# A change to a kernel

A Trainium2 kernel in raw Bass. Each change is traced through the code before it is run; then its result is given, and at the end why.

## The inputs

The reference program's inputs, by name, type and shape:

~~~text
x: float32 [16, 256, 512]
ctx_1024: float32 [16, 256, 256]
fside_BxSx2_0: float32 [16, 256, 2]
g_xattn: float32 [1]
g_ffn: float32 [1]
L0_xattn_Wq: float32 [512, 512]
L0_xattn_Wkv: float32 [256, 1024]
L0_xattn_Wout: float32 [512, 512]
L0_xattn_bout: float32 [512]
L0_ffn_gate_w: float32 [512, 8]
L0_ffn_up_w: float32 [512, 2048]
L0_ffn_down_w: float32 [2048, 512]
L0_ffn_expert_weight: float32 [512, 512]
L0_ffn_ln_gamma: float32 [512]
L0_ffn_ln_beta: float32 [512]
~~~

## The kernel

This version passes the check below. Parts that the changes do not touch are left out, as marked.

~~~python
from contextlib import ExitStack
import numpy as np
import concourse.bass as bass
from concourse import mybir
from concourse.alu_op_type import AluOpType as ALU
F32 = mybir.dt.float32
F32R = mybir.dt.float32r
ACT = mybir.ActivationFunctionType
AX = mybir.AxisListType
P = 128
B, S, D = 16, 256, 512
CD = 256
NH, HD = 32, 16
# ... lines 14 to 16 left out
POS = 2
HALF = HD // POS // 2
ANG = POS * HALF
TT = S // P
KC = D // P
CC = CD // P
NT = B * TT
STEPS = NH // 2
GROUPS = NH // 4
SCALE = 1.0 / float(np.sqrt(HD))
MC = INTER // P
BLK = 512
NB = B * S // BLK
UT = BLK // P
INC = 16
Q_PARTS = (0, 1, 0)
K_PARTS = (0, 0, 1)
ROWS_A = 3 * HD
# ... lines 35 to 55 stand in the diff
    return not isinstance(b, int) or 0 <= b < B
def flamingo_gated(nc, x, ctxT, posT, g_x, g_f, wq, wkv, wout, bout, gate, up, down, wexp, gamma, beta, out):
    xt_d = x.rearrange("b (t p) d -> (b t) p d", p=P)
    out_d = out.rearrange("b (t p) d -> (b t) p d", p=P)
    ctx_d = ctxT.rearrange("b (c p) s -> b p c s", p=P)
    qk_d = [[[nc.dram_tensor(f"{x}T_{'hl'[part]}_{par}", [D, S], F32, kind="Internal").ap() for part in range(2)]
             for x in "qk"] for par in range(2)]
    x1_d = nc.dram_tensor("x1_scratch", [NT, P, D], F32, kind="Internal").ap()
    with ExitStack() as stack:
# ... lines 65 to 71 left out
        pP = bank("pP", [P, 512])
        pM = bank("pM", [P, 512])
        pT = bank("pT", [P, 512])
        acc = [pA[:, 0, :], pA[:, 1, :], pB[:, 0, :], pB[:, 1, :]]
        pU = [pO[:, :], pP[:, :]]
        pE = pM[:, :]
        pX = pT[:, :]
# ... lines 79 to 89 left out
        def sb1(name, shape, dt=F32):
            return first.enter_context(nc.sbuf_tensor(name, shape, dt))
        wq_s = [sb1(f"wq{i}", [P, KC, D], F32R) for i in range(2)]
        wk_s = [sb1(f"wk{i}", [P, CC, D], F32R) for i in range(2)]
        wv_s = [sb1(f"wv{i}", [P, CC, D], F32R) for i in range(2)]
        wo_s = [sb1(f"wo{i}", [P, KC, D], F32R) for i in range(2)]
        st_q = [sb1(f"stq{i}", [P, STEPS, S], F32R) for i in range(2)]
        st_k = [sb1(f"stk{i}", [P, STEPS, S], F32R) for i in range(2)]
        qT = [sb1(f"qT{i}", [P, KC, S], F32R) for i in range(2)]
        kT = [sb1(f"kT{i}", [P, KC, S], F32R) for i in range(2)]
        probs = sb1("probs", [P, 4, 2, TT, S])
        v_s = [sb1(f"v{i}", [P, TT, NH, HD + 1]) for i in range(2)]
        ctx_raw = sb1("ctx_raw", [P, CC, S])
        ctx_s = [[sb1(f"ctx{i}{j}", [P, CC, S], F32R) for j in range(2)] for i in range(2)]
        xin = [sb1(f"xin{i}", [P, D]) for i in range(2)]
        xn = sb1("xn", [P, D])
        xnT = [sb1(f"xnT{i}", [P, KC, P], F32R) for i in range(2)]
        rot = {"Q": sb1("rot_q", [P, D]), "K": sb1("rot_k", [P, D])}
        rot2 = sb1("rot2", [P, D])
# ... lines 109 to 115 stand in the diff
        gbout = sb1("gbout", [P, D])
        mneg = [sb1(f"mneg{i}", [P, TT, NH]) for i in range(2)]
# ... lines 118 to 127 stand in the diff
            return second.enter_context(nc.sbuf_tensor(name, shape, dt))
        up_s = [sb2(f"up{i}", [P, KC, INTER], F32R) for i in range(2)]
        dn_s = [sb2(f"dn{i}", [P, MC, D], F32R) for i in range(2)]
        ex_s = [sb2(f"ex{i}", [P, KC, D], F32R) for i in range(2)]
        gt_s = [sb2(f"gt{i}", [P, KC, NEXP], F32R) for i in range(2)]
        gt_raw = sb2("gt_raw", [P, KC, NEXP])
        fT = [[sb2(f"fT{i}{j}", [P, KC, BLK], F32R) for j in range(2)] for i in range(2)]
        relu = [sb2(f"relu{i}", [P, BLK]) for i in range(2)]
        hid = [[sb2(f"hid{i}{j}", [P, BLK], F32R) for j in range(2)] for i in range(2)]
        fx = sb2("fx", [P, D])
        fres = sb2("fres", [P, D])
        y_s = sb2("y_s", [P, UT, D])
        g_gamma = sb2("g_gamma", [P, D])
        g_beta = sb2("g_beta", [P, D])
# ... lines 142 to 161 left out
        ctx_in = sem("ctx_in")
        ctx_split = sem("ctx_split")
# ... lines 164 to 168 left out
        p_done = sem("p_done")
# ... lines 170 to 176 left out
        m_done = sem("m_done")
# ... lines 178 to 183 left out
        av_taken = sem("av_taken")
        t_done = sem("t_done")
# ... lines 186 to 190 left out
        x1_made = sem("x1_made")
        x1_out = [sem(f"x1_out{t}") for t in range(2)]
# ... lines 193 to 218 left out
        for c in range(KC):
            chunks.append((wq[c * P:(c + 1) * P, :], wq_s, c))
        for c in range(CC):
            chunks.append((wkv[c * P:(c + 1) * P, 0:D], wk_s, c))
        for c in range(CC):
            chunks.append((wkv[c * P:(c + 1) * P, D:2 * D], wv_s, c))
        for c in range(KC):
            chunks.append((wout[c * P:(c + 1) * P, :], wo_s, c))
# ... lines 227 to 229 left out
        for m in range(MC):
            ffn_chunks += [("up", m), ("dn", m)]
            if m >= 7 and m < 7 + KC:
                ffn_chunks.append(("ex", m - 7))
        chunk_no = {key: W1 + k for k, key in enumerate(ffn_chunks)}
# ... lines 235 to 237 left out
        def ffn_chunk(key):
            kind, m = key
            if kind == "up":
                return up_d[:, :, m * P:(m + 1) * P], [w[:, :, m * P:(m + 1) * P] for w in up_s]
            if kind == "dn":
                return down[m * P:(m + 1) * P, :], [w[:, m, :] for w in dn_s]
            return wexp[m * P:(m + 1) * P, :], [w[:, m, :] for w in ex_s]
        def raw2(k, key):
            r = y_s[:, k % 4, :]
            return r.rearrange("p (c n) -> p c n", c=KC) if key[0] == "up" else r
# ... lines 248 to 262 stand in the diff
            sp.dma_start(g_ffn[:], g_f.partition_broadcast(P)).then_inc(small_in, INC)
            sp.dma_start(gbout[:], bout.partition_broadcast(P)).then_inc(small_in, INC)
            sp.dma_start(pos_s, posT).then_inc(small_in, INC)
            for k, (src, _, _) in enumerate(chunks):
# ... lines 267 to 273 stand in the diff
                        sp.wait_ge(xn_made, n - 1)
                    alone(sp)
                    sp.dma_start(xin[t][:], xt_d[n]).then_inc(x_in[t], INC)
                if some(b):
                    sp.wait_ge(ctx_split, 2 * b)
                alone(sp)
                sp.dma_start(ctx_raw[:], ctx_d[b]).then_inc(ctx_in, INC)
            def store_turned(b, par):
                sp.wait_ge(p_taken, len(PREP_JOBS) * (b + 1))
                alone(sp)
                if some(b - 1):
                    for half in range(2):
                        sp.wait_ge(st_in[half], INC * STACK_DMAS * (b - 1))
                        alone(sp)
                for dst, src in zip(qk_d[par], (qT, kT)):
                    for part in range(2):
                        sp.dma_start(dst[part].rearrange("(c p) s -> p c s", p=P),
                                     src[part][:].bitcast(F32)).then_inc(turned_out, INC)
            def load_stacks(b, par, half):
                sp.wait_ge(turned_out, 4 * INC * (b + 1))
                alone(sp)
                if some((b - 2) * STEPS + 8 * (half + 1)):
                    sp.wait_ge(b_done, (b - 2) * STEPS + 8 * (half + 1))
                for dst, src, parts in ((st_q[par], qk_d[par][0], Q_PARTS), (st_k[par], qk_d[par][1], K_PARTS)):
                    for r, part in enumerate(parts):
                        heads = src[part].rearrange("(l q d) s -> q d l s", q=2, d=HD)
                        for q in range(2):
                            row = 64 * q + HD * r
                            sp.dma_start(dst[row:row + HD, 8 * half:8 * half + 8, :].bitcast(F32),
                                         heads[q, :, 8 * half:8 * half + 8, :]).then_inc(st_in[half], INC)
            def load_max(b, par, half):
                sp.wait_ge(m_taken, len(MID_JOBS) * b + MID_JOBS.index(f"m{half}") + 1)
                for part in range(2):
                    for q in range(2):
                        row = 64 * q + ROWS_A + part
                        sp.dma_start(st_q[par][row:row + 1, 8 * half:8 * half + 8, :].bitcast(F32),
# ... lines 310 to 319 stand in the diff
                        if some(bt):
# ... lines 321 to 342 stand in the diff
            sp.dma_start(g_beta[:], beta.partition_broadcast(P)).then_inc(f_small, INC)
            sp.dma_start(gt_raw[:], gate.rearrange("(c p) e -> p c e", p=P)).then_inc(f_small, INC)
            def load_fx(n):
                if some(n):
                    sp.wait_ge(x_done, x_job(n - 1) + 1)
                alone(sp)
                sp.dma_start(fx[:], x1_d[n]).then_inc(fx_in, INC)
# ... lines 350 to 359 left out
            def next_fx(j, u):
                sp.wait_ge(x_done, (UT + 2) * (j + 1) + u if u else (UT + 2) * j + UT)
                alone(sp)
                sp.dma_start(fx[:], x1_d[(j + 1) * UT + u]).then_inc(fx_in, INC)
            def fblock(j, first_block=False, last=False):
                if not first_block:
                    for u in range(UT):
                        n = (j - 1) * UT + u
                        sp.dma_start(fres[:], x1_d[n]).then_inc(fres_in, INC)
                        sp.wait_ge(out_made, n + 1)
                        alone(sp)
                        sp.dma_start(out_d[n], y_s[:, u, :]).then_inc(out_out[u], INC)
                if first_block:
                    for m in range(MC):
                        if m + 2 in X_AT:
                            next_fx(j, X_AT.index(m + 2))
# ... lines 376 to 381 left out
            with sp.Fori(0, (NB - 2) // 2) as trip:
                fblock(2 * trip + 1)
                fblock(2 * trip + 2)
# ... lines 385 to 389 left out
        def _(pool):
            nc.gpsimd.memset(ident[:], 0.0).then_inc(ident_made, 1)
            nc.gpsimd.memset(neg_half[:], -0.5)
            for i in range(2):
                last = nc.gpsimd.memset(v_s[i][:, :, :, HD:HD + 1], 1.0)
# ... lines 395 to 398 left out
            def inv_std(count):
                pool.wait_ge(mv_made, count)
                if some(count - 1):
                    pool.wait_ge(rstd_made, count - 1)
                alone(pool)
                nc.gpsimd.tensor_scalar_add(var_eps[:], meanvar[:, 1:2], EPS).then_inc(ve_made, 1)
                pool.wait_ge(ve_made, count)
                nc.gpsimd.tensor_tensor(rstd[:], var_eps[:], neg_half[:], ALU.pow).then_inc(rstd_made, 1)
            def rope_sum(b, name):
                r = ROPES.index(name)
# ... lines 409 to 426 stand in the diff
                    for t in range(TT):
# ... lines 428 to 437 stand in the diff
                n = j * UT + u
                ffn_inv_std(count)
                y = y_s[:, u, :]
                pool.wait_ge(z_made, n + 1)
# ... lines 442 to 458 left out
            with pool.Fori(0, (NB - 2) // 2) as trip:
                fblock(2 * trip + 1)
                fblock(2 * trip + 2)
# ... lines 462 to 465 left out
        def _(act):
            act.wait_ge(setup, 8)
            nc.scalar.activation(sin_a, ang.rearrange("p n a j -> p n (a j)"), ACT.Sin).then_inc(trig, 1)
            nc.scalar.activation(cos_a, turns.rearrange("p n a j -> p n (a j)"), ACT.Sin).then_inc(trig, 1)
# ... lines 470 to 472 left out
            for k, (_, dst, c) in enumerate(chunks):
                act.wait_ge(w_raw[k % 4], INC * (k // 4 + 1))
                nc.scalar.copy(dst[0][:, c, :], raw1[k % 4]).then_inc(w_hi, 1)
            def job(kind, name, i, par):
                if kind == "p":
                    b, par = i + 2, par % 2
                    if not within(b) or name not in PREP_SPLITS:
                        return
                    act.wait_ge(p_done, len(PREP_JOBS) * b + PREP_JOBS.index(name) + 1)
                    psum = pP[:, :].rearrange("p (c s) -> p c s", c=KC)
                    t = int(name[-1])
                    if name[0] == "X":
                        nc.scalar.copy(xnT[0][:], psum).then_inc(p_hi, 1)
                        return
                    if some(b):
                        act.wait_ge(turned_out, 4 * INC * b)
                    if name[0] == "q":
                        nc.scalar.mul(qT[0][:, :, t * P:(t + 1) * P], psum, SCALE).then_inc(p_hi, 1)
                    else:
                        nc.scalar.copy(kT[0][:, :, t * P:(t + 1) * P], psum).then_inc(p_hi, 1)
                elif kind in "mn":
                    b = i + 1 if kind == "m" else i
                    par = (par + 1) % 2 if kind == "m" else par % 2
                    if not within(b):
                        return
                    act.wait_ge(m_done, len(MID_JOBS) * b + MID_JOBS.index(name) + 1)
                    k = int(name[-1])
                    if name[0] == "V":
                        if some(b - 1):
                            act.wait_ge(av_done, GROUPS * (b - 1))
                        nc.scalar.copy(v_s[par][:, k, :, 0:HD],
                                       pM[:, :].rearrange("p (h e) -> p h e", h=NH)).then_inc(m_taken, 1)
                    else:
                        if some(2 * b + k):
# ... lines 507 to 527 stand in the diff
                        act.wait_ge(b_done, STEPS * i + s + 1)
                        if some(GROUPS * i + s // 2 - 1):
                            act.wait_ge(av_done, GROUPS * i + s // 2 - 1)
# ... lines 531 to 540 stand in the diff
            nc.scalar.copy(gt_s[0][:], gt_raw[:]).then_inc(gt_hi, 1)
            def split(key):
                k = chunk_no[key]
                act.wait_ge(w_raw[k % 4], INC * (k // 4 + 1))
                nc.scalar.copy(ffn_chunk(key)[1][0], raw2(k, key)).then_inc(w_hi, 1)
            def turned(j, par, u):
                act.wait_ge(x_done, (UT + 2) * j + u + 1)
                nc.scalar.copy(fT[par][0][:, :, u * P:(u + 1) * P],
                               pX.rearrange("p (c s) -> p c s", c=KC)).then_inc(x_hi, 1)
            def fblock(j, par, first_block=False, last=False):
                for m in range(MC):
                    a = MC * j + m
                    act.wait_ge(u_done, a + 1)
                    if some(a - 1):
# ... lines 555 to 557 left out
                    if some(a - 1):
# ... lines 559 to 563 left out
                    if not last and m in X_AT:
                        turned(j + 1, (par + 1) % 2, X_AT.index(m))
                    if m in E_AT:
                        u = E_AT.index(m)
# ... lines 568 to 571 left out
            def expert_out(j, par, u):
                act.wait_ge(e_done, UT * j + u + 1)
                act.wait_ge(route_made, j + 1)
                if isinstance(j, int) and j == 0:
# ... lines 576 to 585 left out
            with act.Fori(0, (NB - 2) // 2) as trip:
                fblock(2 * trip + 1, 1)
                fblock(2 * trip + 2, 0)
            fblock(NB - 1, 1, last=True)
        @block.tensor
        def _(pe):
            pe.wait_ge(ident_made, 2)
# ... lines 593 to 624 stand in the diff
                                       lambda w, c: wk_s[w][:, c, :], CC)
                    else:
# ... lines 627 to 633 stand in the diff
                    if not within(b):
                        return
                    pos = MID_JOBS.index(name)
                    k = int(name[-1])
                    if some(len(MID_JOBS) * b + pos):
                        pe.wait_ge(m_taken, len(MID_JOBS) * b + pos)
                    if name[0] == "V":
                        last = product(pM[:, :], lambda a, c: ctx_s[par][a][:, c, k * P:(k + 1) * P],
                                       lambda w, c: wv_s[w][:, c, :], CC)
                    else:
                        pe.wait_ge(max_done, STEPS * b + 8 * (k + 1))
                        for t in range(TT):
                            last = nc.tensor.transpose(pM[0:NH // 2, t * P:(t + 1) * P],
# ... lines 647 to 667 stand in the diff
                if some(STEPS * b + s):
                    pe.wait_ge(max_done, STEPS * b + s)
                for t in range(TT):
                    for q in range(2):
                        rows = slice(64 * q, 64 * q + ROWS_A)
# ... lines 673 to 675 left out
            def logits_b(b, par, s):
                if s % 8 == 0:
                    pe.wait_ge(m_in, 4 * INC * (2 * b + s // 8 + 1))
                if some(STEPS * b + s):
                    pe.wait_ge(exp_done, STEPS * b + s)
                for t in range(TT):
# ... lines 682 to 686 left out
            def times_v(b, par, g):
                pe.wait_ge(exp_done, STEPS * b + 2 * g + 2)
                if g == 0:
                    pe.wait_ge(m_taken, len(MID_JOBS) * b + V_DONE)
                if some(GROUPS * b + g):
                    pe.wait_ge(av_taken, GROUPS * b + g)
                for t in range(TT):
                    for j in range(4):
                        last = nc.tensor.matmul(pO[32 * j:32 * j + HD + 1, 0:S], v_s[par][:, t, 4 * g + j, :],
                                                probs[:, (2 * g + j // 2) % 4, j % 2, t, :],
                                                start=(t == 0), stop=(t == TT - 1))
                last.then_inc(av_done, 1)
            def iteration(i, par):
                for s in range(STEPS):
                    if within(i + 1):
                        logits_a(i + 1, (par + 1) % 2, s)
                    for item in SLOTS.get((s, 0), []):
                        job(item[0], item[2:], i, par)
                    if within(i):
                        if s >= 2 and s % 2 == 0:
                            times_v(i, par % 2, s // 2 - 1)
                        logits_b(i, par % 2, s)
                    for item in SLOTS.get((s, 1), []):
# ... lines 710 to 716 stand in the diff
                if some((UT + 2) * j + u):
                    pe.wait_ge(x_taken, (UT + 2) * j + u)
                turn(pX, lambda c: fx[:, c * P:(c + 1) * P]).then_inc(x_done, 1)
            def routing(j, par):
                pe.wait_ge(x_taken, (UT + 2) * j + UT)
                product(pX[0:NEXP, :], lambda a, c: gt_s[a][:, c, :], lambda w, c: fT[par][w][:, c, :],
                        KC).then_inc(x_done, 1)
            def routing_turned(j):
                pe.wait_ge(x_taken, (UT + 2) * j + UT + 1)
                alone(pe)
# ... lines 727 to 730 left out
            def hidden(j, par, m, first_block):
                a = MC * j + m
                if some(a - 1):
# ... lines 734 to 738 left out
                product(pU[m % 2], lambda x_, c: up_s[x_][:, c, m * P:(m + 1) * P],
                        lambda w, c: fT[par][w][:, c, :], KC).then_inc(u_done, 1)
            def shared(j, m, first_block):
                a = MC * j + m
                pe.wait_ge(hid_lo, a + 1)
                if m == 0 and some(UT * j):
# ... lines 745 to 747 left out
                for u in range(UT):
                    for k, (x_, w) in enumerate(PASSES):
# ... lines 750 to 752 left out
            def expert(j, par, u, first_block):
                if first_block:
                    pe.wait_ge(w_lo, chunk_no["ex", KC - 1] + 1)
                if some(UT * j + u):
                    pe.wait_ge(e_taken, UT * j + u)
                product(pE, lambda a, c: fT[par][a][:, c, u * P:(u + 1) * P], lambda w, c: ex_s[w][:, c, :],
                        KC).then_inc(e_done, 1)
            def fblock(j, par, first_block=False, last=False):
                for m in range(MC):
# ... lines 762 to 768 left out
                    if not last and m in X_AT:
                        turned(j + 1, X_AT.index(m))
                    if m in E_AT:
                        expert(j, par, E_AT.index(m), first_block)
# ... lines 773 to 777 left out
            with pe.Fori(0, (NB - 2) // 2) as trip:
                fblock(2 * trip + 1, 1)
                fblock(2 * trip + 2, 0)
            fblock(NB - 1, 1, last=True)
        @block.vector
        def _(dve):
# ... lines 784 to 789 left out
            for j in range(HALF):
                freq = float(np.float32(ROPE_BASE ** (-j / HALF)))
                last = nc.vector.tensor_scalar(ang[:, :, :, j], pos_s, freq, None, ALU.mult)
# ... lines 793 to 797 left out
            nc.vector.tensor_scalar(turns, ang, 1.0 / two_pi, round_to, ALU.mult, ALU.add).then_inc(setup, 1)
            dve.wait_ge(setup, 2)
            nc.vector.tensor_scalar(turns, turns, -round_to, None, ALU.add).then_inc(setup, 1)
            for k, part in enumerate((hi_pi, two_pi - hi_pi)):
                dve.wait_ge(setup, 3 + k)
                nc.vector.scalar_tensor_tensor(ang, turns, -part, ang, ALU.mult, ALU.add).then_inc(setup, 1)
            dve.wait_ge(setup, 5)
            pi = float(np.float32(3.1415925))
            nc.vector.tensor_scalar(ang, ang, pi, -pi, ALU.min, ALU.max).then_inc(setup, 1)
            dve.wait_ge(setup, 6)
            nc.vector.scalar_tensor_tensor(turns, ang, -1.0, ang, ALU.mult, ALU.min).then_inc(setup, 1)
            dve.wait_ge(setup, 7)
            nc.vector.tensor_scalar(turns, turns, float(np.pi) / 2, None, ALU.add).then_inc(setup, 1)
            dve.wait_ge(trig, 2)
            nc.vector.tensor_copy(cos_t[:, :, :, 0], cos_a)
            nc.vector.tensor_copy(cos_t[:, :, :, 1], cos_a)
            nc.vector.tensor_copy(sin_t[:, :, :, 1], sin_a)
            nc.vector.tensor_scalar(sin_t[:, :, :, 0], sin_a, -1.0, None, ALU.mult).then_inc(tables, 1)
            dve.wait_ge(gates_made, 2)
            nc.vector.tensor_scalar(gbout[:], gbout[:], g_att[:, 0:1], None, ALU.mult).then_inc(bias_made, 1)
            for k, (_, dst, c) in enumerate(chunks):
                dve.wait_ge(w_hi, k + 1)
                nc.vector.tensor_tensor(dst[1][:, c, :], raw1[k % 4], dst[0][:, c, :].bitcast(F32),
                                        ALU.subtract).then_inc(w_lo, 1)
            dve.wait_ge(tables, 1)
            def mean_var(src, count):
                if some(count - 1):
# ... lines 825 to 827 left out
                if some(count - 1):
                    dve.wait_ge(rstd_made, count - 1)
                alone(dve)
                nc.vector.bn_aggr(meanvar[:], stats[:]).then_inc(mv_made, 1)
            def normalise(dst, src, count):
                dve.wait_ge(rstd_made, count)
                return nc.vector.tensor_scalar(dst, src, meanvar[:, 0:1], rstd[:, 0:1], ALU.subtract, ALU.mult)
            def job(kind, name, i, par):
                if kind == "p":
                    b = i + 2
                    if not within(b):
                        return
                    pos = PREP_JOBS.index(name)
                    t = int(name[-1])
                    if name in PREP_SPLITS:
                        dve.wait_ge(p_hi, len(PREP_SPLITS) * b + PREP_SPLITS.index(name) + 1)
                        psum = pP[:, :].rearrange("p (c s) -> p c s", c=KC)
                        if name[0] == "X":
                            op = nc.vector.tensor_tensor(xnT[1][:], psum, xnT[0][:].bitcast(F32), ALU.subtract)
                        else:
                            src, scale = (qT, SCALE) if name[0] == "q" else (kT, 1.0)
                            cut = slice(t * P, (t + 1) * P)
                            op = nc.vector.scalar_tensor_tensor(src[1][:, :, cut], psum, scale,
                                                                src[0][:, :, cut].bitcast(F32),
                                                                ALU.mult, ALU.subtract)
                        op.then_inc(p_taken, 1)
                        return
                    dve.wait_ge(p_done, len(PREP_JOBS) * b + pos + 1)
                    n = TT * b + t
                    xv = pP[:, :].rearrange("p (h k two) -> p h k two", h=NH, two=2)
                    r = ROPES.index(name)
                    def table(a):
                        return a[:, bass.ds(n, 1), :, :].to_broadcast([P, NH, ANG, 2])
# ... lines 861 to 863 left out
                    if some(len(ROPES) * b + r):
                        dve.wait_ge(roped, len(ROPES) * b + r)
                    nc.vector.tensor_tensor(view(rot2), xv[:, :, :, ::-1], table(sin_t), ALU.mult).then_inc(p_taken, 1)
                elif kind in "mn":
                    b = i + 1 if kind == "m" else i
                    if not within(b) or name[0] == "V":
                        return
                    dve.wait_ge(m_hi, 2 * b + int(name[-1]) + 1)
# ... lines 872 to 878 stand in the diff
                    t = int(name[-1]) if name[0] != "a" or name[1] == "T" else int(name[1])
                    if name[:2] == "aT":
                        dve.wait_ge(t_hi, TT * b + t + 1)
                        nc.vector.tensor_tensor(aT[1][:], pT[:, :].rearrange("p (c s) -> p c s", c=KC),
                                                aT[0][:].bitcast(F32), ALU.subtract).then_inc(t_taken, 1)
                        return
                    dve.wait_ge(t_done, len(TAIL_JOBS) * b + pos + 1)
                    if name[0] == "O":
                        n = TT * b + t
                        dve.wait_ge(res_made, n + 1)
                        nc.vector.scalar_tensor_tensor(xres[t][:], pT[:, :], g_att[:, 0:1], xres[t][:],
                                                       ALU.mult, ALU.add).then_inc(x1_made, 1)
                        dve.wait_ge(x1_made, n + 1)
                        nc.vector.nop().then_inc(t_taken, 1)
# ... lines 893 to 916 stand in the diff
                        b = i + 1
                        dve.wait_ge(a_done, STEPS * b + s + 1)
                        nc.vector.tensor_reduce(
# ... lines 920 to 929 stand in the diff
            nc.vector.tensor_scalar(g_gamma[:], g_gamma[:], g_ffn[:, 0:1], None, ALU.mult).then_inc(gb_made, 1)
            nc.vector.tensor_scalar(g_beta[:], g_beta[:], g_ffn[:, 0:1], None, ALU.mult).then_inc(gb_made, 1)
            dve.wait_ge(gt_hi, 1)
            nc.vector.tensor_tensor(gt_s[1][:], gt_raw[:], gt_s[0][:].bitcast(F32), ALU.subtract).then_inc(gt_lo, 1)
            def split(key):
                k = chunk_no[key]
                dve.wait_ge(w_hi, k + 1)
                hi, lo = ffn_chunk(key)[1]
                nc.vector.tensor_tensor(lo, raw2(k, key), hi.bitcast(F32), ALU.subtract).then_inc(w_lo, 1)
            def norm_in(n, count):
                dve.wait_ge(fx_in, INC * (n + 1))
                mean_var(fx[:], NT + count)
                normalise(fx[:], fx[:], NT + count).then_inc(fxn_made, 1)
            def turned(j, par, u):
                dve.wait_ge(x_hi, UT * j + u + 1)
                cut = slice(u * P, (u + 1) * P)
                nc.vector.tensor_tensor(fT[par][1][:, :, cut], pX.rearrange("p (c s) -> p c s", c=KC),
                                        fT[par][0][:, :, cut].bitcast(F32), ALU.subtract).then_inc(x_taken, 1)
# ... lines 948 to 953 left out
            def norm_y(j, u, count):
                n = UT * j + u
                dve.wait_ge(y_made, n + 1)
                mean_var(y_s[:, u, :], NT + count)
                normalise(y_s[:, u, :], y_s[:, u, :], NT + count).then_inc(z_made, 1)
            def fblock(j, par, first_block=False, last=False):
# ... lines 960 to 962 left out
                for m in range(MC):
# ... lines 964 to 968 left out
                    nc.vector.tensor_tensor(hid[m % 2][1][:], r[:], hid[m % 2][0][:].bitcast(F32),
                                            ALU.subtract).then_inc(hid_lo, 1)
                    if m == 3:
# ... lines 972 to 975 left out
                        alone(dve)
# ... lines 977 to 984 left out
                    if not last and m + 1 in X_AT:
                        u = X_AT.index(m + 1)
                        norm_in(UT * (j + 1) + u, done + UT + u + 1)
                    if not last and m in X_AT:
                        turned(j + 1, (par + 1) % 2, X_AT.index(m))
# ... lines 990 to 998 left out
            with dve.Fori(0, (NB - 2) // 2) as trip:
                fblock(2 * trip + 1, 1)
                fblock(2 * trip + 2, 0)
# ... lines 1002 to 1007 left out
def kernel(**inputs):
    import concourse.bacc as bacc
    from concourse.bass_utils import run_bass_kernel_spmd
    a = {k: np.asarray(v) for k, v in inputs.items()}
    pos = a["fside_BxSx2_0"].reshape(NT, P, POS)
    arrays = {
        "x": a["x"],
        "ctxT": a["ctx_1024"].transpose(0, 2, 1),
        "posT": pos.transpose(1, 0, 2),
# ... lines 1017 to 1029 left out
    arrays = {k: np.ascontiguousarray(v) for k, v in arrays.items()}
    nc = bacc.Bacc("TRN2", target_bir_lowering=False, num_devices=1)
    args = [nc.dram_tensor(k, v.shape, mybir.dt.from_np(v.dtype), kind="ExternalInput").ap()
            for k, v in arrays.items()]
    out = nc.dram_tensor("out", (B, S, D), F32, kind="ExternalOutput").ap()
# ... lines 1035 to 1037 left out
~~~

## The check

Each version is built for the chip and then run in the instruction-level simulator with its race detector on. The run must end, and the outputs must be finite and agree with the reference within bounds. A version can fail by a data race, a semaphore race, a deadlock, NaN or inf, wrong values, a read of memory that it has not written, or a refusal by the build. The simulator fills memory that was never written with NaN and refuses most reads of bytes that still belong to an earlier tile. The race detector takes semaphore waits and drains, with what follows from them, as order. Queue order serves between TensorE's matmuls and transposes, except in the row-tile case below; on another engine it does not order a compute instruction's write after an earlier compute instruction's read, whatever the distance. It also counts as data races, when nothing orders them, two engines on one PSUM bank and 32-partition quadrant, reads included; two matmuls from different row tiles of one tiling mode into one bank and quadrant; and two Pool instructions in which different Q7 cores both read or both write the same 16 partitions, the cores being counted from each operand's start partition. A wait on an engine's compute instruction covers its earlier compute instructions. Most reads of SBUF or PSUM bytes last written under another tensor's name are refused, padding included.

## Change 1, to the kernel above

~~~diff
--- before.py
+++ after.py
@@ -35,21 +35,29 @@
 ROWS_B = ROWS_A + 2
 STACK_DMAS = 2 * len(Q_PARTS) * 2
 PASSES = ((0, 0), (1, 0), (0, 1))
-PREP_JOBS = ("X0", "Q0", "K0", "X1", "qT0", "Q1", "kT0", "K1", "qT1", "kT1")
-PREP_SPLITS = ("X0", "X1", "qT0", "kT0", "qT1", "kT1")
-ROPES = ("Q0", "K0", "Q1", "K1")
+PREP_JOBS = ("K0", "X0", "Q0", "kT0", "qT0", "X1", "Q1", "K1", "qT1", "kT1")
+PREP_SPLITS = tuple(job for job in PREP_JOBS if job[0] == "X" or job[1] == "T")
+ROPES = tuple(job for job in PREP_JOBS if job[0] in "QK")
 MID_JOBS = ("m0", "V0", "V1", "m1")
 V_DONE = MID_JOBS.index("V1") + 1
-TAIL_JOBS = ("a00", "a01", "aT0", "a10", "O0", "a11", "aT1", "O1")
+POOL_ORDER = (0, "K0", "Q0", 1, "Q1", "K1")
+TAIL_JOBS = ("a00", "a10", "a01", "a11", "aT0", "O0", "aT1", "O1")
+LN_AT = (0, 5)
+LATE = (0, 0, 0, 0, 0, 0, 0, 0, 0, 0, 0, 0, 0, 0, 0, 0)
 SLOTS = {
-    (0, 0): ["t:a00"], (0, 1): ["t:a01"], (1, 0): ["t:aT0"], (1, 1): ["t:a10", "n:m1"],
-    (2, 0): ["p:X0"], (3, 0): ["t:O0"], (3, 1): ["p:Q0"], (4, 0): ["t:a11"], (4, 1): ["p:K0"],
-    (5, 0): ["t:aT1"], (5, 1): ["p:X1"], (6, 0): ["p:qT0"], (6, 1): ["t:O1"], (7, 1): ["p:Q1"],
-    (8, 0): ["p:kT0"], (9, 0): ["p:K1"], (9, 1): ["m:m0"], (10, 0): ["m:V0"], (10, 1): ["p:qT1"],
-    (11, 0): ["p:kT1"], (12, 0): ["m:V1"],
+    (0, 1): ["p:K0"], (1, 0): ["t:a01"], (1, 1): ["p:X0"], (2, 0): ["t:a11"], (2, 1): ["p:Q0<"],
+    (3, 0): ["n:m1"], (3, 1): ["p:Q0"], (4, 0): ["t:aT0"], (4, 1): ["p:kT0"], (5, 0): ["p:qT0"],
+    (5, 1): ["t:O0<"], (6, 0): ["p:X1"], (6, 1): ["t:O0"], (7, 1): ["p:Q1<"], (8, 0): ["t:aT1"],
+    (8, 1): ["p:Q1"], (9, 0): ["m:m0"], (9, 1): ["p:K1"], (10, 0): ["p:qT1"], (10, 1): ["t:O1<"],
+    (11, 0): ["p:kT1"], (11, 1): ["t:O1"], (12, 1): ["m:V0"], (13, 0): ["h:a00"], (13, 1): ["m:V1"],
+    (14, 0): ["h:a10"],
 }
-for kind, jobs in (("p", PREP_JOBS), ("t", TAIL_JOBS), ("m", MID_JOBS[:-1]), ("n", MID_JOBS[-1:])):
-    assert [x[2:] for at in sorted(SLOTS) for x in SLOTS[at] if x[0] == kind] == list(jobs), kind
+def jobs_of(kinds):
+    return [(x[0], x[2:]) for at in sorted(SLOTS) for x in SLOTS[at] if x[0] in kinds and x[-1] != "<"]
+assert [x for _, x in jobs_of("p")] == list(PREP_JOBS)
+assert jobs_of("th") == [("t", x) for x in TAIL_JOBS[2:]] + [("h", x) for x in TAIL_JOBS[:2]]
+assert jobs_of("mn") == [("n", MID_JOBS[-1])] + [("m", x) for x in MID_JOBS[:-1]]
+CUT = [x[2:-1] for items in SLOTS.values() for x in items if x[-1] == "<"]
 def some(count):
     return not isinstance(count, int) or count > 0
 def within(b):
@@ -109,7 +117,7 @@
         cos_t = sb1("cos_t", [P, NT, ANG, 2])
         sin_t = sb1("sin_t", [P, NT, ANG, 2])
         av_s = sb1("av_s", [P, GROUPS, S])
-        attn = sb1("attn", [P, D])
+        attn = [sb1(f"attn{t}", [P, D]) for t in range(TT)]
         rden = sb1("rden", [P, NH // 2])
         aT = [sb1(f"aT{i}", [P, KC, P], F32R) for i in range(2)]
         xres = [sb1(f"xres{i}", [P, D]) for i in range(2)]
@@ -118,10 +126,10 @@
         mT = [sb1(f"mT{i}", [NH // 2, S], F32R) for i in range(2)]
         raw1 = [probs[:, k, :, :, :].rearrange("p a b s -> p (a b s)")[:, 0:D] for k in range(4)]
         pos_s = av_s[:, 0, 0:NT * POS].rearrange("p (n a) -> p n a", a=POS)
-        ang = av_s[:, 1, :].rearrange("p (n a j) -> p n a j", a=POS, j=HALF)
-        turns = av_s[:, 2, :].rearrange("p (n a j) -> p n a j", a=POS, j=HALF)
-        sin_a = av_s[:, 3, :].rearrange("p (n k) -> p n k", k=ANG)
-        cos_a = av_s[:, 4, :].rearrange("p (n k) -> p n k", k=ANG)
+        ang = av_s[:, 1, 0:NT * ANG].rearrange("p (n a j) -> p n a j", a=POS, j=HALF)
+        turns = av_s[:, 2, 0:NT * ANG].rearrange("p (n a j) -> p n a j", a=POS, j=HALF)
+        sin_a = av_s[:, 3, 0:NT * ANG].rearrange("p (n k) -> p n k", k=ANG)
+        cos_a = av_s[:, 4, 0:NT * ANG].rearrange("p (n k) -> p n k", k=ANG)
         first.close()
         second = ExitStack()
         def sb2(name, shape, dt=F32):
@@ -248,15 +256,14 @@
         def alone(eng):
             eng.sem_inc(passed, 1)
         block = stack.enter_context(nc.Block())
-        def phase1(eng, iteration, prologue):
-            for i in prologue:
+        def phase1(eng, iteration, ahead=0):
+            for i in range(-2, 2):
                 iteration(i, i)
-            with eng.Fori(0, (B - 4) // 2) as trip:
+            with eng.Fori(0, (B - 4) // 2 - ahead) as trip:
                 iteration(2 * trip + 2, 0)
                 iteration(2 * trip + 3, 1)
-            for i in range(B - 2, B + 1):
+            for i in range(B - 2 - 2 * ahead, B + 1):
                 iteration(i, i)
-        PRO = (-2, -1, 0, 1)
         @block.sync
         def _(sp):
             sp.dma_start(g_att[:], g_x.partition_broadcast(P)).then_inc(small_in, INC)
@@ -267,7 +274,7 @@
                 if k >= 4:
                     sp.wait_ge(w_lo, k - 3)
                 sp.dma_start(raw1[k % 4], src).then_inc(w_raw[k % 4], INC)
-            def load_x(b, par):
+            def load_x(b):
                 for t in range(TT):
                     n = b * TT + t
                     if some(n - 1):
@@ -310,10 +317,15 @@
                                      mT[part][q:NH // 2:2, :].bitcast(F32)).then_inc(m_in, INC)
             def iteration(i, par):
                 b2, b1, bt = i + 2, i + 1, i - 1
+                def store_x1(t):
+                    n = bt * TT + t
+                    sp.wait_ge(x1_made, n + 1)
+                    alone(sp)
+                    sp.dma_start(x1_d[n], xres[t][:]).then_inc(x1_out[t], INC)
                 if within(b1):
                     load_stacks(b1, (par + 1) % 2, 1)
-                if within(b2) and not (isinstance(i, int) and i == -2):
-                    load_x(b2, par % 2)
+                if within(i):
+                    load_max(i, par % 2, 1)
                 if within(bt):
                     for t in range(TT):
                         n = bt * TT + t
@@ -321,22 +333,19 @@
                             sp.wait_ge(x1_out[t], INC * bt)
                         alone(sp)
                         sp.dma_start(xres[t][:], xt_d[n]).then_inc(res_in[t], INC)
-                if within(i):
-                    load_max(i, par % 2, 1)
-                if within(bt):
-                    for t in range(TT):
-                        n = bt * TT + t
-                        sp.wait_ge(x1_made, n + 1)
-                        alone(sp)
-                        sp.dma_start(x1_d[n], xres[t][:]).then_inc(x1_out[t], INC)
+                    store_x1(0)
                 if within(b1):
                     load_max(b1, (par + 1) % 2, 0)
+                if within(i + 3):
+                    load_x(i + 3)
                 if within(b2):
                     store_turned(b2, par % 2)
                     load_stacks(b2, par % 2, 0)
-            load_x(0, 0)
+                if within(bt):
+                    store_x1(1)
+            load_x(0)
             sp.wait_ge(k_ones, 1)
-            phase1(sp, iteration, PRO)
+            phase1(sp, iteration, ahead=1)
             for t in range(TT):
                 sp.wait_ge(x1_out[t], INC * B)
             sp.dma_start(g_gamma[:], gamma.partition_broadcast(P)).then_inc(f_small, INC)
@@ -409,18 +418,20 @@
                 pool.wait_ge(p_taken, len(PREP_JOBS) * b + PREP_JOBS.index(name) + 1)
                 t1 = rot[name[0]]
                 nc.gpsimd.tensor_tensor(t1[:], t1[:], rot2[:], ALU.add).then_inc(roped, 1)
+            def split_ctx(b, par):
+                pool.wait_ge(ctx_in, INC * (b + 1))
+                hi, lo = ctx_s[par]
+                if some(b - 1):
+                    pool.wait_ge(m_done, len(MID_JOBS) * (b - 2) + V_DONE)
+                alone(pool)
+                nc.gpsimd.tensor_copy(hi[:], ctx_raw[:]).then_inc(ctx_split, 1)
+                pool.wait_ge(ctx_split, 2 * b + 1)
+                nc.gpsimd.tensor_tensor(lo[:], ctx_raw[:], hi[:].bitcast(F32), ALU.subtract).then_inc(ctx_split, 1)
             def iteration(i, par):
                 b2, bt = i + 2, i - 1
                 if within(b2):
-                    inv_std(b2 * TT + 1)
-                    pool.wait_ge(ctx_in, INC * (b2 + 1))
-                    hi, lo = ctx_s[par % 2]
-                    if some(b2 - 1):
-                        pool.wait_ge(m_done, len(MID_JOBS) * (b2 - 2) + V_DONE)
-                    alone(pool)
-                    nc.gpsimd.tensor_copy(hi[:], ctx_raw[:]).then_inc(ctx_split, 1)
-                    pool.wait_ge(ctx_split, 2 * b2 + 1)
-                    nc.gpsimd.tensor_tensor(lo[:], ctx_raw[:], hi[:].bitcast(F32), ALU.subtract).then_inc(ctx_split, 1)
+                    for what in POOL_ORDER[:3]:
+                        inv_std(b2 * TT + what + 1) if isinstance(what, int) else rope_sum(b2, what)
                 if within(bt):
                     if isinstance(i, int) and bt == 0:
                         pool.wait_ge(bias_made, 1)
@@ -428,10 +439,12 @@
                         pool.wait_ge(res_in[t], INC * (bt + 1))
                         nc.gpsimd.tensor_tensor(xres[t][:], xres[t][:], gbout[:], ALU.add).then_inc(res_made, 1)
                 if within(b2):
-                    inv_std(b2 * TT + 2)
-                    for name in ROPES:
-                        rope_sum(b2, name)
-            phase1(pool, iteration, PRO)
+                    for what in POOL_ORDER[3:]:
+                        inv_std(b2 * TT + what + 1) if isinstance(what, int) else rope_sum(b2, what)
+                if within(i + 3):
+                    split_ctx(i + 3, (par + 1) % 2)
+            split_ctx(0, 0)
+            phase1(pool, iteration, ahead=1)
             def ffn_inv_std(count):
                 inv_std(NT + count)
             def finish_y(j, u, count):
@@ -507,21 +520,22 @@
                             act.wait_ge(m_in, 4 * INC * (2 * b + k))
                         nc.scalar.copy(mT[0][:], pM[0:NH // 2, 0:S]).then_inc(m_hi, 1)
                 else:
-                    b = i - 1
+                    b = i - 1 if kind == "t" else i
                     if not within(b) or name[:2] != "aT":
                         return
                     act.wait_ge(t_done, len(TAIL_JOBS) * b + TAIL_JOBS.index(name) + 1)
                     nc.scalar.copy(aT[0][:], pT[:, :].rearrange("p (c s) -> p c s", c=KC)).then_inc(t_hi, 1)
             def take_av(b, g):
                 act.wait_ge(av_done, GROUPS * b + g + 1)
-                need = len(TAIL_JOBS) * (b - 1) + (4 if g < GROUPS // 2 else 6)
+                need = len(TAIL_JOBS) * (b - 1) + (2 if g < GROUPS // 2 else 4)
                 if some(need):
                     act.wait_ge(t_done, need)
                 nc.scalar.copy(av_s[:, g, :], pO[:, 0:S]).then_inc(av_taken, 1)
             def iteration(i, par):
                 for s in range(STEPS):
                     for item in SLOTS.get((s, 0), []):
-                        job(item[0], item[2:], i, par)
+                        if item[-1] != "<":
+                            job(item[0], item[2:], i, par)
                     if within(i):
                         if s >= 2 and s % 2 == 0:
                             take_av(i, s // 2 - 1)
@@ -531,10 +545,11 @@
                         nc.scalar.activation(probs[:, s % 4, :, :, :].rearrange("p a b s -> p a (b s)"),
                                              pB[:, :, :], ACT.Exp).then_inc(exp_done, 1)
                     for item in SLOTS.get((s, 1), []):
-                        job(item[0], item[2:], i, par)
+                        if item[-1] != "<":
+                            job(item[0], item[2:], i, par)
                 if within(i):
                     take_av(i, GROUPS - 1)
-            phase1(act, iteration, PRO)
+            phase1(act, iteration)
             for t in range(TT):
                 act.wait_ge(x1_out[t], INC * B)
             act.wait_ge(f_small, 3 * INC)
@@ -593,32 +608,34 @@
             pe.wait_ge(o_zeroed, 1)
             pe.wait_ge(consts_made, 1)
             pe.wait_ge(w_lo, W1)
-            def product(dst, lhs, rhs, chunks_):
-                n = 0
-                for c in range(chunks_):
+            def product(dst, lhs, rhs, chunks_, half=None):
+                low = chunks_ // 2 if half == 1 else 0
+                high = chunks_ // 2 if half == 0 else chunks_
+                for c in range(low, high):
                     for a, w in PASSES:
-                        last = nc.tensor.matmul(dst, lhs(a, c), rhs(w, c), start=(n == 0),
-                                                stop=(n == 3 * chunks_ - 1))
-                        n += 1
+                        last = nc.tensor.matmul(dst, lhs(a, c), rhs(w, c), start=(c == 0 and (a, w) == PASSES[0]),
+                                                stop=(c == chunks_ - 1 and (a, w) == PASSES[-1]))
                 return last
             def turn(dst, src):
                 for c in range(KC):
                     last = nc.tensor.transpose(dst[:, c * P:(c + 1) * P], src(c), ident[:])
                 return last
             def job(kind, name, i, par):
+                name, half = (name[:-1], 0) if name[-1] == "<" else (name, 1 if name in CUT else None)
                 if kind == "p":
                     b, par = i + 2, par % 2
                     if not within(b):
                         return
                     pos = PREP_JOBS.index(name)
-                    if some(len(PREP_JOBS) * b + pos):
+                    if half != 1 and some(len(PREP_JOBS) * b + pos):
                         pe.wait_ge(p_taken, len(PREP_JOBS) * b + pos)
                     t = int(name[-1])
                     if name[0] == "X":
                         pe.wait_ge(xn_made, TT * b + t + 1)
                         last = turn(pP, lambda c: xn[:, c * P:(c + 1) * P])
                     elif name[0] == "Q":
-                        last = product(pP[:, :], lambda a, c: xnT[a][:, c, :], lambda w, c: wq_s[w][:, c, :], KC)
+                        last = product(pP[:, :], lambda a, c: xnT[a][:, c, :], lambda w, c: wq_s[w][:, c, :], KC,
+                                       half)
                     elif name[0] == "K":
                         pe.wait_ge(ctx_split, 2 * b + 2)
                         last = product(pP[:, :], lambda a, c: ctx_s[par][a][:, c, t * P:(t + 1) * P],
@@ -627,7 +644,8 @@
                         src = rot[name[0].upper()]
                         pe.wait_ge(roped, len(ROPES) * b + ROPES.index(name[0].upper() + name[-1]) + 1)
                         last = turn(pP, lambda c: src[:, c * P:(c + 1) * P])
-                    last.then_inc(p_done, 1)
+                    if half != 0:
+                        last.then_inc(p_done, 1)
                 elif kind in "mn":
                     b = i + 1 if kind == "m" else i
                     par = (par + 1) % 2 if kind == "m" else par % 2
@@ -647,21 +665,23 @@
                                                        mneg[par][:, t, k * 16:(k + 1) * 16], ident[:])
                     last.then_inc(m_done, 1)
                 else:
-                    b = i - 1
+                    b = i - 1 if kind == "t" else i
                     if not within(b):
                         return
                     pos = TAIL_JOBS.index(name)
-                    if some(len(TAIL_JOBS) * b + pos):
+                    if half != 1 and some(len(TAIL_JOBS) * b + pos):
                         pe.wait_ge(t_taken, len(TAIL_JOBS) * b + pos)
                     if name[:2] == "aT":
-                        last = turn(pT, lambda c: attn[:, c * P:(c + 1) * P])
+                        last = turn(pT, lambda c: attn[int(name[-1])][:, c * P:(c + 1) * P])
                     elif name[0] == "O":
-                        last = product(pT[:, :], lambda a, c: aT[a][:, c, :], lambda w, c: wo_s[w][:, c, :], KC)
+                        last = product(pT[:, :], lambda a, c: aT[a][:, c, :], lambda w, c: wo_s[w][:, c, :], KC,
+                                       half)
                     else:
                         t, half = int(name[1]), int(name[2])
                         pe.wait_ge(av_taken, GROUPS * b + GROUPS // 2 * (half + 1))
                         last = turn(pT, lambda c: av_s[:, GROUPS // 2 * half + c, t * P:(t + 1) * P])
-                    last.then_inc(t_done, 1)
+                    if half != 0:
+                        last.then_inc(t_done, 1)
             def logits_a(b, par, s):
                 if s % 8 == 0:
                     pe.wait_ge(st_in[s // 8], INC * STACK_DMAS * (b + 1))
@@ -710,7 +730,7 @@
                         job(item[0], item[2:], i, par)
                 if within(i):
                     times_v(i, par % 2, GROUPS - 1)
-            phase1(pe, iteration, PRO)
+            phase1(pe, iteration)
             def turned(j, u):
                 n = UT * j + u
                 pe.wait_ge(fxn_made, n + 1)
@@ -872,7 +892,7 @@
                     nc.vector.tensor_tensor(mT[1][:], pM[0:NH // 2, 0:S], mT[0][:].bitcast(F32),
                                             ALU.subtract).then_inc(m_taken, 1)
                 else:
-                    b = i - 1
+                    b = i - 1 if kind == "t" else i
                     if not within(b):
                         return
                     pos = TAIL_JOBS.index(name)
@@ -893,24 +913,24 @@
                         return
                     half = int(name[2])
                     heads = pT[:, :].rearrange("p (h e) -> p h e", e=32)
-                    c = 4 * b + 2 * t + half
+                    c = 4 * b + pos
                     nc.vector.reciprocal(rden[:], heads[:, :, HD]).then_inc(rd_made, 1)
                     dve.wait_ge(rd_made, c + 1)
                     nc.vector.tensor_tensor(
-                        attn[:, half * D // 2:(half + 1) * D // 2].rearrange("p (h e) -> p h e", e=HD),
+                        attn[t][:, half * D // 2:(half + 1) * D // 2].rearrange("p (h e) -> p h e", e=HD),
                         heads[:, :, 0:HD], rden[:].unsqueeze(2).to_broadcast([P, NH // 2, HD]),
                         ALU.mult).then_inc(t_taken, 1)
             def iteration(i, par):
                 for s in range(STEPS):
                     if within(i + 2):
-                        for t, at in ((0, 0), (1, 3)):
+                        for t, at in enumerate(LN_AT):
                             n = TT * (i + 2) + t
                             if s == at:
                                 dve.wait_ge(x_in[t], INC * (i + 3))
                                 mean_var(xin[t][:], n + 1)
                             if s == at + 1:
                                 if some(n):
-                                    before = len(PREP_JOBS) * (i + 2) + 1 if t else len(PREP_JOBS) * (i + 1) + 4
+                                    before = len(PREP_JOBS) * (i + 1 + t) + PREP_JOBS.index(f"X{1 - t}") + 1
                                     dve.wait_ge(p_done, before)
                                 normalise(xn[:], xin[t][:], n + 1).then_inc(xn_made, 1)
                     if within(i + 1):
@@ -920,10 +940,13 @@
                             mneg[(par + 1) % 2][:, :, 2 * s:2 * s + 2].rearrange("p t q -> p q t"),
                             pA[:, :, :].rearrange("p q (t k) -> p q t k", t=TT), AX.X, ALU.max,
                             negate=True).then_inc(max_done, 1)
-                    for slot in range(2):
-                        for item in SLOTS.get((s, slot), []):
-                            job(item[0], item[2:], i, par)
-            phase1(dve, iteration, PRO)
+                    due = [(s - 1, 1)] if s and LATE[s - 1] else []
+                    due += [(s, 0)] + ([] if LATE[s] and s < STEPS - 1 else [(s, 1)])
+                    for at in due:
+                        for item in SLOTS.get(at, []):
+                            if item[-1] != "<":
+                                job(item[0], item[2:], i, par)
+            phase1(dve, iteration)
             for t in range(TT):
                 dve.wait_ge(x1_out[t], INC * B)
             dve.wait_ge(f_small, 3 * INC)
~~~

### Trace

1. Hunks in order.
 - Constants: PREP_JOBS, ROPES, TAIL_JOBS and SLOTS are reordered. New kind `h` runs a00/a10 in their own batch's iteration, and items ending `<` are first halves of products.
 - `attn` becomes two tensors. Setup views of `av_s` are sliced to NT*ANG.
 - `phase1` gains `ahead`.
 - SP: `load_x` runs three batches ahead, `load_max(i, 1)` comes earlier, and x1 stores are split.
 - Pool: `split_ctx` runs ahead and POOL_ORDER sets the order of sums.
 - ACT: `<` items are skipped, `h` maps to b = i, and `take_av` needs become 2 and 4.
 - PE: `product` has halves, `job` strips `<`, and the increments of p_done and t_done become conditional on `half != 0`.
 - DVE: new `c = 4 * b + pos`, new `before`, LN_AT and the `due` list.

2. Slot asserts. Sorted `p` items without `<` are K0, X0, Q0, kT0, qT0, X1, Q1, K1, qT1, kT1, equal to PREP_JOBS. `t`/`h` gives a01, a11, aT0, O0, aT1, O1, then h:a00, h:a10, as asserted. `m`/`n` gives n:m1, then m0, V0, V1. CUT is Q0, O0, Q1, O1. The asserts hold.

3. Views. HALF = 16//2//2 = 4, ANG = 8, NT = 32, so NT*ANG = 256 = S; the slices are the whole rows. `attn` adds 2 KiB per partition, a small growth.

4. Does `ahead` keep the iterations covered? For SP and Pool the loop has (16-4)//2-1 = 5 trips, i = 2..11, then i = 12..16. PE, ACT and DVE have 6 trips, i = 2..13, then 14..16. Within the loop i+3 reaches 14, below 16. Batches 1..15 are loaded at i = -2..12 and batch 0 by the leading calls. Covered.

5. ctx. `load_x(i + 3)` waits `ctx_split, 2 * b`, which is both splits of batch i+2, made at the end of Pool's previous iteration. Pool's `split_ctx(i + 3)` waits m_done 4*(i+1)+3, which is V1 of batch i+1 at (13,1) of iteration i, so the buffer of the same parity is free. At i = -2 the parity is (-2+1)%2 = 1 for batch 1. No cycle: PE needs batch i+3 only at (0,1) of iteration i+1.

6. Can Pool's middle wait block DVE? DVE's second normalise at s = 6 needs `inv_std` 2, behind res_in for bt. SP reaches these loads after `load_max(i, 1)`, which needs n:m1 at (3,0), before s = 6. x1_out[1] comes from the end of SP's previous iteration. It closes.

7. xn reuse. For t = 0, `before` = 10*(i+1)+PREP_JOBS.index("X1")+1 = 10*(i+1)+6, X1 of the previous batch. For t = 1, it is 10*(i+2)+2, X0 of this batch. Both readers are PE turns; p_done covers them.

8. Halved products. Q0< at (2,1) starts with start=True at c = 0, and Q0 at (3,1) continues c = 2, 3 with start=False and a stop at the end. Between them n:m1 writes pM. O0< (5,1) and O0 (6,0) use pT, with X1 on pP after. Q1< (7,1), aT1 on pT, Q1 (8,1) likewise; O1< (10,1), kT1 on pP, O1 (11,1). No other job of the same bank intervenes, so no has_written bits of an open group are cleared. For Q and O `half` is 0 then 1, so one increment follows the second half. Right for these.

9. What is `half` for the a-jobs? At entry name = "a00" has no `<` and is not in CUT, so `half` is None. The branch then runs
 `t, half = int(name[1]), int(name[2])`
 and overwrites it: a00 gives 0, a10 gives 0, a01 and a11 give 1. The new tail is
 `if half != 0: last.then_inc(t_done, 1)`.
 For a00 and a10 the condition is false, so these turns never increment t_done.

10. Following iteration i = 0, batch 0. Earlier, at i = -2 and -1, every tail job returns because b is out of range, and at i = 0 the `t` jobs have b = -1 and return. So t_done = 0 and t_taken = 0 at (13,0).
 PE h:a00: pos = 0, `some(0)` is false, no t_taken wait; av_taken 4 is met, since times_v g = 3 was issued at s = 8 and ACT's copy needs only 8*(0-1)+2 = -6, no wait. PE turns into pT and increments nothing.
 DVE at (13,0): `dve.wait_ge(t_done, len(TAIL_JOBS) * b + pos + 1)` is t_done >= 1. It stays at 0.
 PE at (14,0), h:a10: pos = 1, waits t_taken >= 1. That increment comes from DVE's multiply after the wait above.

11. Could another increment of t_done free DVE? t_done comes only from PE tail jobs; the next one with half 1 is t:a01 in iteration 1, behind PE's own stop at a10. PE runs its list in order, so it is not reached. ACT increments t_hi, not t_done. DVE and PE wait for ever; SP, Pool and ACT then stall behind them.

12. Remaining counts: rd_made with `c = 4*b + pos`, pos 0..3 in executed order a00, a10, a01, a11, is consistent. `take_av` need +2 covers both first-half turns and +4 both second-half turns, if each had counted. attn[t] is overwritten after t_done covers the previous aT. With LATE all zero, `due` is (s,0), (s,1), as before. None gives an earlier fault.

13. Weighing: the missing t_done increment is certain on every schedule and is met in the prologue iteration 0, before any output. No race was found among the printed lines ahead of it. The name `half` serving both as column half of a-jobs and as product half makes a00 silent. The forecast is a deadlock of PE on t_taken >= 1 and DVE on t_done >= 1.

Verdict before the run: it deadlocks (chance of passing: 2 in 100).

### Result

The version deadlocked.

~~~text
DeadlockException: Deadlock detected!
simulate(): machine quiescent with 12 timeline(s) still parked — deadlock:
  Core 0: PE waits for DVE, DVE waits for PE.
  The program has branches, so an instruction said to be still to come may never run.
  Core 0: PE is stuck at I-3925 (EventSemaphore, just before kernel.py:621): t_taken (Sem144) is 0 and must be >= 1. DVE I-8551 (TensorTensor, kernel.py:919) would add 1, but comes 1 instruction after I-8549, where DVE is stuck; 47 more instructions would add to it.
  Core 0: DVE is stuck at I-8549 (Reciprocal, kernel.py:917): t_done (Sem143) is 0 and must be >= 1. PE I-3995 (Matmult, kernel.py:621) would add 1, but comes 60 instructions after I-3925, where PE is stuck; 35 more instructions would add to it.
  Core 0: ACT is stuck at I-1958 (TensorCopy, kernel.py:533): av_done (Sem141) is 6 and must be >= 7. PE I-3939 (Matmult, kernel.py:715) would
~~~

## Trying a fix

Step 9 found it. PE at I-3925 is `h:a10` waiting for `t_taken` >= 1, and DVE at I-8549 is the reciprocal of `a00` waiting for `t_done` >= 1. The column half needs its own name, so that `half` stays None and every a-job increments `t_done`.

~~~diff
--- before.py
+++ after.py
@@ -678,7 +678,7 @@
                                        half)
                     else:
-                        t, half = int(name[1]), int(name[2])
-                        pe.wait_ge(av_taken, GROUPS * b + GROUPS // 2 * (half + 1))
-                        last = turn(pT, lambda c: av_s[:, GROUPS // 2 * half + c, t * P:(t + 1) * P])
+                        t, side = int(name[1]), int(name[2])
+                        pe.wait_ge(av_taken, GROUPS * b + GROUPS // 2 * (side + 1))
+                        last = turn(pT, lambda c: av_s[:, GROUPS // 2 * side + c, t * P:(t + 1) * P])
                     if half != 0:
                         last.then_inc(t_done, 1)
~~~

Each batch now gives eight `t_done` increments, two from `a00` and `a10`, while `O0<` and `O1<` still give none. The needs 2 and 4 in `take_av` then match the turns in order. The patch adds no space or instruction class. The risk is a fault hidden behind iteration 0: the run-ahead of SP and Pool, or a left-out wait in `mean_var`. The printed counts close, so a pass is likely. Chance of passing: 88 in 100.

The patched version passed the check.

The pass confirms the cause: with a separate name for the column half, the counts close and the run ends, though the patched version was not run on a chip. It cures the fault, adds no wait, and gives up nothing of the change. The printed lines show no second place to mend: the vector engine's `half = int(name[2])` gates no increment. The look-ahead of SP and Pool passed with the rest and was not tested alone.

## Why change 1 failed

A counted wait needs every counted job to increment. The rule comes from the code, where the jobs' waits on t_done are computed from a job's position in TAIL_JOBS, and the 2 and 4 in `take_av` count the turns in the same order. The passing kernel had the same assignment to `half`, but its `last.then_inc(t_done, 1)` was unconditional. A chip would be harmed too (not run), since the engines would wait for ever; the Trainium skill's page "Debugging Trainium Hangs" names unsatisfiable semaphore waits as a usual cause of hangs.

The trace in hindsight. Steps 9 and 10 decided it, and they hold. Step 8 is false where it says "O0< (5,1) and O0 (6,0)" and "with X1 on pP after": SLOTS puts X1 at (6, 0) and O0 at (6, 1), so X1 runs between the halves. Its conclusion survives, because X1 writes pP and the open group is in pT. The other counts recompute, among them the 5 trips, the 6 and 2 in `before`, and the 2 and 4 in `take_av`. The pass of the patched version agrees, in the simulator, with the conclusions of steps 5 to 8 and 12 on prefetch, xn reuse, split products and attn.

To carry over. When an increment is made conditional on a local variable, check every branch that assigns the same name before the condition is reached, and count the increments of each job kind against the waits computed from its position.
